# Re-timing of start-up loads, second-batch key projections, the output projection and the first two experts' gate products in a fused attention and mixture-of-experts block

A Trainium2 kernel in raw Bass, reviewed for correctness before it was run.

## The reference

~~~python
import numpy as np
import jax
import jax.numpy as jnp
def _softmax(x, axis=-1):
    return jax.nn.softmax(x, axis=axis)
def _gelu(x):
    return jax.nn.gelu(x, approximate=True)
def _silu(x):
    return jax.nn.silu(x)
def _sigmoid(x):
    return jax.nn.sigmoid(x)
def _layernorm(x, axis=-1, eps=1e-05):
    m = jnp.mean(x, axis=axis, keepdims=True)
    v = jnp.var(x, axis=axis, keepdims=True)
    return (x - m) / jnp.sqrt(v + eps)
def _scatter_add(tgt, idx, src, axis=0):
    return tgt.at[idx].add(src)
def _segment_sum(src, seg, n):
    return jax.ops.segment_sum(src, seg, n)
kernel_name = 'mk_flamingo_gated_d1_seqx_r8_7691e2'
def setup_inputs(seed: int=0):
    np.random.seed(seed)
    _w = jnp.asarray
    def _rec_inputs():
        import jax
        import jax.numpy as jnp
        _rk = jax.random.key(seed)
        x = -0.0002928 + 1 * jax.random.normal(jax.random.fold_in(_rk, 1), (8, 56, 128), jnp.float32)
        _lenS = 56 - jax.random.randint(jax.random.fold_in(_rk, 7), (8,), 0, max(1, 56 // 4) + 1, jnp.int32)
        _lenS2 = 1500 - jax.random.randint(jax.random.fold_in(_rk, 8), (8,), 0, max(1, 1500 // 4) + 1, jnp.int32)
        _ctx_1024P = jax.random.normal(jax.random.fold_in(_rk, 11), (8, 16, 128), jnp.float32)
        _ctx_1024c = jax.random.dirichlet(jax.random.fold_in(_rk, 511), 0.3 * jnp.ones((16,), jnp.float32), (8, 1500))
        _ctx_1024t = jnp.einsum('bsk,bkd->bsd', _ctx_1024c, _ctx_1024P)
        _ctx_1024t = _ctx_1024t * jax.lax.rsqrt(jnp.mean(jnp.square(_ctx_1024t)) + 1e-12) * 0.953939
        ctx_1024 = 2.81802e-05 + 1.00001 * (_ctx_1024t + 0.3 * jax.random.normal(jax.random.fold_in(_rk, 611), (8, 1500, 128), jnp.float32))
        _g = jax.random.normal(jax.random.fold_in(_rk, 9001), (2, 1), jnp.float32)
        _g = jnp.sign(_g) * jnp.maximum(jnp.abs(_g), 1.0) + (_g == 0) * 1.0
        g_xattn = _g[0]
        g_ffn = _g[1]
        return (x, ctx_1024, g_xattn, g_ffn)
    x, ctx_1024, g_xattn, g_ffn = _rec_inputs()
    def _L0_xattn_setup():
        import jax, jax.numpy as jnp
        import numpy as np
        D_MODEL = 128
        N_HEADS = 16
        HEAD_DIM = D_MODEL // N_HEADS
        key = jax.random.key(seed)
        k1, k2, k3, k4, k5, k6 = jax.random.split(key, 6)
        B, T_q, T_kv = (4, 128, 512)
        s = 1.0 / np.sqrt(D_MODEL)
        return {'query': jax.random.normal(k1, (B, T_q, D_MODEL), dtype=jnp.float32), 'kv_source': jax.random.normal(k2, (B, T_kv, D_MODEL), dtype=jnp.float32), 'w_q': jax.random.normal(k3, (D_MODEL, D_MODEL), dtype=jnp.float32) * s, 'w_k': jax.random.normal(k4, (D_MODEL, D_MODEL), dtype=jnp.float32) * s, 'w_v': jax.random.normal(k5, (D_MODEL, D_MODEL), dtype=jnp.float32) * s, 'w_o': jax.random.normal(k6, (D_MODEL, D_MODEL), dtype=jnp.float32) * s}
    _L0_xattn_all = _L0_xattn_setup()
    _L0_xattn_in = {k: v for k, v in _L0_xattn_all.items() if k in ('w_q', 'w_k', 'w_v', 'w_o')}
    del _L0_xattn_all
    def _L0_ffn_setup():
        import jax, jax.numpy as jnp
        import numpy as np
        H = 128
        F = 512
        E = 8
        TOP_K = 2
        B, S = (1, 256)
        key = jax.random.key(seed)
        k0, k1, k2, k3 = jax.random.split(key, 4)
        hidden_states = jax.random.normal(k0, (B, S, H), dtype=jnp.float32)
        gate_w = jax.random.normal(k1, (E, H), dtype=jnp.float32) * 0.02
        gate_up_w = jax.random.normal(k2, (E, 2 * F, H), dtype=jnp.float32) * 0.02
        down_w = jax.random.normal(k3, (E, H, F), dtype=jnp.float32) * 0.02
        return {'hidden_states': hidden_states, 'gate_w': gate_w, 'gate_up_w': gate_up_w, 'down_w': down_w}
    _L0_ffn_all = _L0_ffn_setup()
    _L0_ffn_in = {k: v for k, v in _L0_ffn_all.items() if k in ('gate_w', 'gate_up_w', 'down_w')}
    del _L0_ffn_all
    return {'x': x, 'ctx_1024': ctx_1024, 'g_xattn': g_xattn, 'g_ffn': g_ffn, 'L0_xattn_w_q': _L0_xattn_in['w_q'], 'L0_xattn_w_k': _L0_xattn_in['w_k'], 'L0_xattn_w_v': _L0_xattn_in['w_v'], 'L0_xattn_w_o': _L0_xattn_in['w_o'], 'L0_ffn_gate_w': _L0_ffn_in['gate_w'], 'L0_ffn_gate_up_w': _L0_ffn_in['gate_up_w'], 'L0_ffn_down_w': _L0_ffn_in['down_w']}
def reference(x, ctx_1024, g_xattn, g_ffn, L0_xattn_w_q, L0_xattn_w_k, L0_xattn_w_v, L0_xattn_w_o, L0_ffn_gate_w, L0_ffn_gate_up_w, L0_ffn_down_w):
    import jax
    import jax.numpy as jnp
    def _L0_xattn_ref(query, kv_source, w_q, w_k, w_v, w_o):
        import jax, jax.numpy as jnp
        import numpy as np
        D_MODEL = 128
        N_HEADS = 16
        HEAD_DIM = D_MODEL // N_HEADS
        B, T_q, _ = query.shape
        T_kv = kv_source.shape[1]
        q = (query @ w_q.T).reshape(B, T_q, N_HEADS, HEAD_DIM)
        k = (kv_source @ w_k.T).reshape(B, T_kv, N_HEADS, HEAD_DIM)
        v = (kv_source @ w_v.T).reshape(B, T_kv, N_HEADS, HEAD_DIM)
        scale = HEAD_DIM ** (-0.5)
        attn = jax.nn.softmax(jnp.einsum('bqhd,bkhd->bhqk', q, k) * scale, axis=-1)
        out = jnp.einsum('bhqk,bkhd->bqhd', attn, v).reshape(B, T_q, D_MODEL)
        return out @ w_o.T
    def _L0_ffn_ref(hidden_states, gate_w, gate_up_w, down_w):
        import jax, jax.numpy as jnp
        import numpy as np
        H = 128
        F = 512
        E = 8
        TOP_K = 2
        B, S = (1, 256)
        b, s, h = hidden_states.shape
        x = hidden_states.reshape(-1, h)
        router_logits = x @ gate_w.T
        probs = jax.nn.softmax(router_logits.astype(jnp.float32), axis=-1)
        topw, sel = jax.lax.top_k(probs, TOP_K)
        topw = topw / jnp.sum(topw, axis=-1, keepdims=True)
        topw = topw.astype(x.dtype)
        combine = jnp.sum(jax.nn.one_hot(sel, E, dtype=x.dtype) * topw[..., None], axis=1)
        gu = jnp.einsum('th,efh->etf', x, gate_up_w)
        gate, up = (gu[..., :F], gu[..., F:])
        hact = up * jax.nn.gelu(gate, approximate=False)
        expert_out = jnp.einsum('etf,ehf->eth', hact, down_w)
        out = jnp.einsum('eth,te->th', expert_out, combine)
        return out.reshape(b, s, h)
    x = x + jnp.tanh(g_xattn[0]) * _L0_xattn_ref(_layernorm(x, axis=-1), ctx_1024, L0_xattn_w_q, L0_xattn_w_k, L0_xattn_w_v, L0_xattn_w_o)
    x = x + jnp.tanh(g_ffn[0]) * _L0_ffn_ref(_layernorm(x, axis=-1), L0_ffn_gate_w, L0_ffn_gate_up_w, L0_ffn_down_w)
    return x
_drawn_inputs = setup_inputs
def setup_inputs(seed=0):
    import zlib
    import numpy as np
    out = dict(_drawn_inputs(seed))
    spreads = {}
    factors = {'L0_ffn_gate_w': 8.0, 'L0_ffn_gate_up_w': 7.562, 'L0_ffn_down_w': 7.538}
    for name, (base, spread) in spreads.items():
        noise = np.random.default_rng([zlib.crc32(name.encode()), seed]).standard_normal(out[name].shape)
        drawn = base * np.exp(spread * noise) if base else spread * noise
        out[name] = jnp.asarray(drawn.astype(out[name].dtype))
    for name, factor in factors.items():
        out[name] = (out[name] * factor).astype(out[name].dtype)
    return out
~~~

## The kernel before

This version passed the check below.

Parts that the change does not touch are left out, as marked.

~~~python
from contextlib import ExitStack
import concourse.bass as bass
from concourse import mybir
B, TQ, D = 8, 56, 128
TK = 1500
H, HD = 16, 8
E, F = 8, 512
EPS = 1e-5
SCALE = HD ** -0.5
TOK = B * TQ
NR = 4
RT = TOK // NR
KT = -(-TK // 128)
LAST = TK - 128 * (KT - 1)
KPAD = 128 * KT
NCH = 3
CK = 512
PARTS = [(0, CK), (CK, TK - CK)]
G, GC = 4, 4 * TQ
NP, PC = 8, 2 * TQ
SC = H * TQ
VP = 17
VW = VP * (NP - 1) + 32
HP = NP // 2
MR = 96
KR = MR + 2 * HP
MOVES = 16 * 3
NU = 2 * B
RUN = 4
RUNS = KT // RUN
FIRST_EXP = 3
FIRST_NORM = 3
UM = NCH * HP
AHEAD = UM // 2
RING = UM + 3
RING0 = UM + AHEAD + 3
TAIL = 7
NB = 3
FT = F // 128
OWN = (NR - 1) * RT
COMB_MADE = 11
def chunk(n):
    return CK * n, min(CK, TK - CK * n)
def max_product(n, first):
    if first and n < HP:
        return n, 0
# ... lines 47 to 49 left out
def flamingo_block(nc, x, ctxT, g_attn, g_ffn, wqT, wkT, wvT, wo, gwT, guT, dnT, out):
    f32, f32r = mybir.dt.float32, mybir.dt.float32r
    ALU, ACT, AX = mybir.AluOpType, mybir.ActivationFunctionType, mybir.AxisListType
    with ExitStack() as stack:
        def sb(name, shape, dt=f32):
            return stack.enter_context(nc.sbuf_tensor(name, shape, dt))
        def pb(name, shape):
            return stack.enter_context(nc.psum_tensor(name, shape, f32))
        def sem(name):
            return stack.enter_context(nc.semaphore(name))
# ... lines 60 to 113 left out
        GATE, UP, DOWN = range(3)
# ... lines 115 to 125 left out
        yT = o_flat[:, 2 * TOK:3 * TOK]
        blank = k_full[:, 0:CK]
        q_full = [k_full[64:MR, CK * (g - 1):CK * (g - 1) + TOK] for g in (2, 3)]
        score_ps = pb("score_ps", [128, 3, 512])
        max_ps = pb("max_ps", [128, 3, 512])
        o_ps = pb("o_ps", [128, 512])
        misc_ps = pb("misc_ps", [128, 512])
        q_banks = [max_ps[:, 0, :], max_ps[:, 1, :], o_ps[:, :], misc_ps[:, :]]
        token_banks = [misc_ps[:, D * r:D * r + D] for r in range(NR)]
        xT_ps = max_ps[:, 1, :]
        gate_banks = [score_ps[:, 0, :], score_ps[:, 1, :]]
        up_banks = [score_ps[:, 2, :], misc_ps[:, :], max_ps[:, 2, :]]
        out_banks = gate_banks + up_banks[0:2]
        x_loaded, wo_loaded, ffn_loaded, g_loaded = map(sem, ("x_loaded", "wo_loaded", "ffn_loaded", "g_loaded"))
        wk_loaded, wq_loaded, wv_loaded = map(sem, ("wk_loaded", "wq_loaded", "wv_loaded"))
        ctx_begun = [sem("ctx_begun0"), sem("ctx_begun1")]
        ctx_loaded = [sem("ctx_loaded0"), sem("ctx_loaded1")]
        kx_begun = [sem("kx_begun0"), sem("kx_begun1")]
        kx_loaded = [[sem(f"kx_loaded{u}{g}") for g in range(2)] for u in range(4)]
        consts, mask_ready, select_all, cleared, pool_step = map(sem, ("consts", "mask_ready", "select_all", "cleared", "pool_step"))
        scratch_ready = sem("scratch_ready")
        var_ready, rstd_ready, xn_ready, xT_done, xT_saved = map(sem, ("var_ready", "rstd_ready", "xn_ready", "xT_done", "xT_saved"))
        q_done, q_high_saved, q_low_saved, q_full_saved, q_rest_saved = map(
            sem, ("q_done", "q_high_saved", "q_low_saved", "q_full_saved", "q_rest_saved"))
        k_done, k_saved, k_low_saved = map(sem, ("k_done", "k_saved", "k_low_saved"))
# ... lines 151 to 192 left out
        def move_keys(eng, par, h, g, part, landed):
            start, size = part
            r = 32 * (2 * h + g)
            for row, src in ((0, k_high), (1, k_low), (2, k_high)):
                eng.dma_start(kx[32 * row:32 * row + 32, 2 * par + h, g, start:start + size].bitcast(f32),
                              src[r:r + 32, par, start:start + size].bitcast(f32)).then_inc(landed, 16)
        @block.sync
        def _(sp):
            def move_unit(par, h):
                for g in range(2):
                    move_keys(sp, par, h, g, (0, TK), kx_loaded[2 * par + h][g])
            sp.dma_start(x_sb[:, :, :], x).then_inc(x_loaded, 16)
            sp.dma_start(wk_sb[:, :], wkT).then_inc(wk_loaded, 16)
            sp.dma_start(ctx_sb[:, 0, 0:CK], ctxT[0][:, 0:CK]).then_inc(ctx_begun[0], 16)
            sp.dma_start(ctx_sb[:, 0, CK:2 * CK], ctxT[0][:, CK:2 * CK]).then_inc(ctx_begun[1], 16)
            sp.dma_start(ctx_sb[:, 0, 2 * CK:TK], ctxT[0][:, 2 * CK:TK]).then_inc(ctx_loaded[0], 16)
            sp.dma_start(ctx_sb[:, 1, 0:TK], ctxT[1]).then_inc(ctx_loaded[1], 16)
            sp.wait_ge(k_low_saved, 1)
            for g in range(2):
                move_keys(sp, 0, 0, g, PARTS[0], kx_begun[g])
            sp.wait_ge(k_low_saved, NCH)
            for g in range(2):
                move_keys(sp, 0, 0, g, PARTS[1], kx_loaded[0][g])
            move_unit(0, 1)
            sp.wait_ge(v_done, NCH)
            sp.dma_start(ctx_sb[:, 0, 0:TK], ctxT[2]).then_inc(ctx_loaded[0], 16)
            sp.wait_ge(k_low_saved, 2 * NCH)
            move_unit(1, 0)
            move_unit(1, 1)
            sp.dma_start(wo_sb[:, :, :], wo).then_inc(wo_loaded, 16)
            def body(i, par, ctx_next=True):
                b = batch(i, par)
                if ctx_next:
                    sp.wait_ge(v_done, NCH * (b + 2))
                    sp.dma_start(ctx_sb[:, 1 - par, 0:TK], ctxT[b + 3]).then_inc(ctx_loaded[1 - par], 16)
                sp.wait_ge(k_low_saved, NCH * (b + 3))
                sp.wait_ge(scores_done, KT * (2 * b + 1))
                move_unit(par, 0)
                sp.wait_ge(scores_done, KT * (2 * b + 2))
                move_unit(par, 1)
                load_expert(b)
            def load_expert(e):
                sp.dma_start(gu_sb[:, e, :], guT[:, e, :]).then_inc(ffn_loaded, 16)
                sp.dma_start(dn_sb[:, e, :, :], dnT[:, e, :, :]).then_inc(ffn_loaded, 16)
            with sp.Fori(0, 2) as i:
                body(i, 0)
# ... lines 239 to 241 left out
            for e in range(B - 2, E):
                load_expert(e)
            sp.wait_ge(out_ready, NR)
            sp.dma_start(out, out_sb[:, :, :]).then_inc(stored, 16)
            sp.wait_ge(stored, 16)
        @block.gpsimd
        def _(pool):
# ... lines 249 to 315 left out
            ones_rows(3)
            def normalise(i, par, h, turn=RING + RUN):
                u = unit(i, par, h)
                half = "p (s c) -> p s c"
                pool.wait_ge(max_taken, ring(u, turn) + 1)
                nc.gpsimd.tensor_tensor(o_norm[:, i, 2 * h:2 * h + 2, par, :],
                                        o_sb[:, PC * h:PC * h + PC].rearrange(half, s=2),
                                        inv_den[:, PC * h:PC * h + PC].rearrange(half, s=2), ALU.mult
                                        ).then_inc(o_norm_ready, 1)
            def body(i, par):
                b = batch(i, par)
# ... lines 327 to 335 left out
            with pool.Fori(0, B // 2 - 1) as i:
                body(i, 0)
                body(i, 1)
            pool.wait_ge(scores_done, KT * (NU - 4) + 1)
            stage(B - 1, 1, 1)
            normalise(3, 0, 0)
            def weights_rest(kind, e, par, made):
                pool.wait_ge(weights_high, made)
                nc.gpsimd.tensor_tensor(weight_parts[:, kind, par, 1, :], weights_of(kind, e),
                                        weight_parts[:, kind, par, 0, :].bitcast(f32), ALU.subtract
                                        ).then_inc(weights_low, 1)
            def split_weights(kind, e, made):
                nc.gpsimd.tensor_copy(weight_parts[:, kind, e, 0, :], weights_of(kind, e)).then_inc(weights_high, 1)
                weights_rest(kind, e, e, made)
            def select(e, par):
                nc.gpsimd.tensor_copy(expert_now[:, par, :], expert_sel[:, e, :].bitcast(f32)).then_inc(select_ready, 1)
            pool.wait_ge(ffn_loaded, 16 * (1 + 2 * E))
            pool.wait_ge(scores_done, KT * (NU - 2))
            split_weights(GATE, 0, 1)
            normalise(3, 0, 1)
            pool.wait_ge(nm_step, 3 * NU)
            split_weights(GATE, 1, 2)
            pool.wait_ge(var_ready, 2)
# ... lines 359 to 378 left out
                e = batch(i, par)
                pool.wait_ge(up_done, FT * e + 1)
                select(e + 1, 1 - par)
                weights_rest(UP, e + 1, 1 - par, e + 16)
            with pool.Fori(0, 2) as i:
                expert(i, 0)
                expert(i, 1)
            expert(2, 0)
            last_expert(2, 1)
            last_expert(3, 0)
        @block.scalar
        def _(act):
            act.dma_start(wq_sb[:, :, :], wqT).then_inc(wq_loaded, 16)
            act.dma_start(wv_sb[:, :], wvT).then_inc(wv_loaded, 16)
            act.dma_start(gates[:, 0:1], g_attn.partition_broadcast(128)).then_inc(g_loaded, 16)
            act.dma_start(gates[:, 1:2], g_ffn.partition_broadcast(128)).then_inc(g_loaded, 16)
            act.dma_start(gw_sb[:, :], gwT).then_inc(ffn_loaded, 16)
            act.wait_ge(scratch_ready, 1)
            nc.scalar.activation(scratch[:, :], scratch[:, :], ACT.Exp).then_inc(exp_done, FIRST_EXP)
            def k_copy(b, par, n, bank, whole=True):
                start, size = chunk(n)
                act.wait_ge(k_done, NCH * b + n + 1)
                nc.scalar.activation(k_high[:, par, start:start + size], bank[:, 0:size], ACT.Copy
                                     ).then_inc(k_saved, 1 if whole else 2)
                if whole:
                    nc.scalar.activation(k_full[:, start:start + size], bank[:, 0:size], ACT.Copy).then_inc(k_saved, 1)
            def keys_moved(i, par):
                for h in range(2):
                    for g in range(2):
                        act.wait_ge(kx_loaded[2 * par + h][g], MOVES * (i + 1))
            def v_copy(b, par, n):
                act.wait_ge(v_done, 3 * b + n + 1)
                dst = v_sb[:, par, 4 * n:4 * n + 4, 0:VP * NP].rearrange("k t (p c) -> k t p c", p=NP)[:, :, :, 0:16]
                src = misc_ps[:, :].rearrange("k (t p c) -> k t p c", t=4, p=NP)
                nc.scalar.activation(dst, src, ACT.Copy).then_inc(v_saved, 1)
            def exp_tile(i, par, h, t):
                act.wait_ge(scores_done, KT * unit(i, par, h) + t + 1)
                nc.scalar.activation(probs[:, (KT * h + t) % 8, :], score_ps[:, t % 3, 0:SC // 2],
                                     ACT.Exp, scale=SCALE).then_inc(exp_done, 1)
            def o_copy(i, par, h):
                u = unit(i, par, h)
                act.wait_ge(o_norm_ready, u + FIRST_NORM - 1)
                act.wait_ge(pv_done, RUNS * (u + 1))
                nc.scalar.activation(o_sb[:, PC * h:PC * h + PC], o_ps[:, PC * h:PC * h + PC], ACT.Copy
                                     ).then_inc(o_saved, 1)
            def q_copy(g):
                act.wait_ge(q_done, g + 1)
                nc.scalar.activation(q_parts[:, g, :], q_banks[g][0:MR, 0:TOK], ACT.Copy).then_inc(q_high_saved, 1)
            k_copy(0, 0, 0, score_ps[:, 0, :], whole=False)
            act.wait_ge(xT_done, 1)
            nc.scalar.activation(xnT[:, :], misc_ps[:, 0:TOK], ACT.Copy).then_inc(xT_saved, 1)
            k_copy(0, 0, 1, score_ps[:, 1, :], whole=False)
# ... lines 431 to 435 left out
            for g in (2, 3):
                nc.scalar.activation(q_full[g - 2], q_banks[g][64:MR, 0:TOK], ACT.Copy).then_inc(q_full_saved, 1)
            act.wait_ge(cleared, 2)
            for n in range(NCH):
                v_copy(0, 0, n)
            act.wait_ge(g_loaded, 32)
            nc.scalar.activation(tanh_g[:, :], gates[:, :], ACT.Tanh).then_inc(tanh_ready, 1)
            act.wait_ge(q_rest_saved, 2)
            for n in range(NCH):
                k_copy(1, 1, n, score_ps[:, n, :])
            v_copy(1, 1, 0)
            def evacuate(i, par, h, c):
# ... lines 448 to 450 left out
                elif h == 1 and c == 2:
                    act.wait_ge(pv_done, RUNS * (2 * b + 1) + 1)
                    v_copy(b + 2, par, 0)
                else:
                    if h == 0:
                        keys_moved(i, par)
                    k_copy(b + 2, par, (c + 1) % NCH, misc_ps)
            def attention(i, par, h, jobs=(0, 1, 2)):
                for c in range(RUNS):
                    for t in range(RUN * c, RUN * c + RUN):
# ... lines 461 to 471 left out
            for t in range(KT):
                exp_tile(3, 1, 0, t)
            for t in range(KT):
                exp_tile(3, 1, 1, t)
                if t == 2:
                    o_copy(3, 1, 0)
            o_copy(3, 1, 1)
            act.wait_ge(xT_done, 2)
            nc.scalar.activation(xnT[:, 0:OWN], xT_ps[:, 0:OWN], ACT.Copy).then_inc(xT_saved, 1)
            nc.scalar.activation(x_high[:, 0:OWN], xT_ps[:, 0:OWN], ACT.Copy).then_inc(xT_saved, 1)
            def weights_copy(kind, e, par):
                nc.scalar.activation(weight_parts[:, kind, par, 0, :], weights_of(kind, e), ACT.Copy).then_inc(weights_high, 1)
            def gelu(e, par, j):
                act.wait_ge(gate_done, FT * e + j + 1)
                nc.scalar.activation(gelu_sb[:, par, j, :], gate_banks[j % 2][:, 0:TOK], ACT.Gelu).then_inc(gelu_ready, 1)
            act.wait_ge(ffn_loaded, 16 * (1 + 2 * E))
            act.wait_ge(xT_done, 3)
            nc.scalar.activation(xnT[:, OWN:TOK], xT_ps[:, OWN:TOK], ACT.Copy).then_inc(xT_saved, 1)
            nc.scalar.activation(x_high[:, OWN:TOK], xT_ps[:, OWN:TOK], ACT.Copy).then_inc(xT_saved, 1)
            act.wait_ge(router_step, 2)
            nc.scalar.activation(pr[:, :, :], logits[:, :, :], ACT.Exp).then_inc(logits_exp, 1)
            nc.scalar.activation(scratch[:, :], tanh_g[:, 0:1], ACT.Gelu)
            act.wait_ge(pv_done, RUNS * NU)
            for n in range(2 * FT):
                if n == FT:
                    weights_copy(GATE, 2, 0)
                gelu(n // FT, n // FT, n % FT)
            act.wait_ge(combT_done, 1)
            nc.scalar.activation(combT, max_ps[0:16, 1, 0:TOK], ACT.Copy).then_inc(combT_saved, 1)
            def expert(i, par, split_gate=True):
                e = batch(i, par)
                def next_gelu(j):
                    gelu(e + 2, par, j)
                for j in range(FT):
                    act.wait_ge(hact_full, FT * e + j + 1)
                    nc.scalar.activation(hact_parts[:, j, 0, :], hact[:, j, :], ACT.Copy).then_inc(hact_high, 1)
                    if j == 1:
                        next_gelu(0)
                weights_copy(UP, e + 1, 1 - par)
# ... lines 511 to 522 left out
            weights_copy(UP, E - 1, 1)
            act.wait_ge(down_done, E * FT)
            nc.scalar.activation(yT, o_ps[:, 0:TOK], ACT.Copy).then_inc(y_saved, 1)
        @block.vector
        def _(dve):
            ln = [0]
            def layer_norm(src, turn, first, end, between=None):
                for r in range(first, end):
                    nc.vector.bn_stats(stats[:, r, :], src[:, r, :]).then_inc(ln_step, 1)
# ... lines 532 to 535 left out
                    ln[0] += 1
                dve.wait_ge(ln_step, ln[0])
                nc.vector.tensor_scalar(var_eps[:, first:end], mean_var[:, first:end, 1], EPS, None, ALU.add
                                        ).then_inc(var_ready, 1)
                if between:
                    between()
                dve.wait_ge(rstd_ready, turn)
                for r in range(first, end):
                    nc.vector.tensor_scalar(xn[:, r, :], src[:, r, :], mean_var[:, r, 0:1], rstd[:, r:r + 1],
                                            ALU.subtract, ALU.mult).then_inc(xn_ready, 1)
            def attended(turn, first, end):
                for r in range(first, end):
                    dve.wait_ge(wo_done, turn - 1)
                    nc.vector.scalar_tensor_tensor(x1[:, r, :], token_banks[r][0:RT, :], tanh_g[0:RT, 0:1],
                                                   x_sb[:, r, :], ALU.mult, ALU.add).then_inc(x1_ready, 1)
                dve.wait_ge(x1_ready, end)
                layer_norm(x1, turn, first, end)
            def k_rest(b, n, bank):
                start, size = chunk(n)
                dve.wait_ge(k_saved, 2 * (NCH * b + n + 1))
                nc.vector.tensor_tensor(k_low[:, 0, start:start + size], bank[:, 0:size],
                                        k_high[:, 0, start:start + size].bitcast(f32), ALU.subtract
                                        ).then_inc(k_low_saved, 1)
            def take_max(turn, bank, n, first=False, turns=1):
                p, c = max_product(n, first)
                size = chunk(c)[1]
                dve.wait_ge(max_done, turn + 1)
                nc.vector.reduce_max(part_max[:, p, c:c + 1], max_ps[0:PC, bank, 0:size],
                                     AX.X).then_inc(max_taken, turns)
            def negate_max(v, taken):
# ... lines 566 to 572 left out
                dve.wait_ge(nm_step, 3 * v + 3)
            def max_rows(turn, bank, par, h, turns=1):
                dve.wait_ge(max_done, turn + 1)
                dst = qx[MR:KR, par, 2 * h:2 * h + 2, :].rearrange("r g (p c) -> r (g p) c", p=2)
                full = [2 * HP, HP, PC]
                nc.vector.tensor_tensor(dst, bc(max_ps[0:2 * HP, bank, 0:PC].unsqueeze(1), full),
                                        bc(pair_mask[:, :].unsqueeze(2), full), ALU.mult).then_inc(max_taken, turns)
            def invert(u, h, turn, bank):
                dve.wait_ge(o_norm_ready, u + FIRST_NORM - 1)
                dve.wait_ge(max_done, turn + 1)
                nc.vector.reciprocal(inv_den[:, PC * h:PC * h + PC], max_ps[:, bank, 0:PC]).then_inc(max_taken, 1)
            nc.vector.memset(blank, 0.0).then_inc(blank_ready, 1)
            nc.vector.memset(scratch[:, :], 0.0).then_inc(scratch_ready, 1)
            nc.vector.memset(ctx_sb[:, 0, TK:KPAD], 0.0).then_inc(o_norm_ready, 1)
            nc.vector.memset(ctx_sb[:, 1, TK:KPAD], 0.0).then_inc(o_norm_ready, FIRST_NORM - 1)
            nc.vector.memset(o_sb[:, PC:2 * PC], 1.0).then_inc(o_saved, 1)
            values = v_sb[:, :, :, 0:VP * NP].rearrange("k a t (p c) -> k (a t) p c", p=NP)
# ... lines 590 to 618 left out
            for n in range(2, AHEAD):
                take_max(UM + 1 + n, (1 + n) % 3, n, turns=3 if n == AHEAD - 1 else 1)
            def attention(i, par, h, after=True):
                u = unit(i, par, h)
                for n in range(RUN):
# ... lines 624 to 647 left out
            invert(NU - 1, 1, ring(NU - 2, TAIL + 2), (TAIL + 2) % 3)
            dve.wait_ge(max_taken, ring(NU - 2, TAIL + 2) + 1)
            nc.vector.tensor_tensor(o_norm[:, NR - 1, 2:4, 1, :], o_sb[:, PC:2 * PC].rearrange("p (s c) -> p s c", s=2),
                                    inv_den[:, PC:2 * PC].rearrange("p (s c) -> p s c", s=2), ALU.mult
# ... lines 652 to 745 left out
        def _(pe):
# ... lines 747 to 756 left out
            def scores(i, par, h, t, rows=0):
                if t == 0:
                    pe.wait_ge(max_taken, rows)
                    pe.wait_ge(kx_ones, 2 * par + h + 1)
                pe.wait_ge(exp_done, KT * unit(i, par, h) + t + FIRST_EXP - 2)
                m = 128 if t < KT - 1 else LAST
                for g in range(2):
                    last = nc.tensor.matmul(score_ps[0:m, t % 3, GC * g:GC * g + GC],
                                            kx[0:KR, 2 * par + h, g, 128 * t:128 * t + m],
                                            qx[0:KR, par, 2 * h + g, :], start=True, stop=True)
                last.then_inc(scores_done, 1)
            def next_bank(turn):
                pe.wait_ge(max_taken, turn - 2)
            def max_scores(i, par, h, n, turn, bank, first=False, turns=1):
                v, slot = unit(i, par, h), 2 * par + h
                p, c = max_product(n, first)
# ... lines 773 to 782 left out
            def attend(i, par, h, q):
# ... lines 784 to 787 left out
                for t in range(RUN * q, RUN * q + RUN):
                    m = 128 if t < KT - 1 else LAST
                    for j in range(HP):
                        p = HP * h + j
                        last = nc.tensor.matmul(o_ps[32 * j:32 * j + 32, PC * h:PC * h + PC],
                                                v_sb[0:m, par, t, VP * p:VP * p + 32],
                                                probs[0:m, (KT * h + t) % 8, PC * j:PC * j + PC],
                                                start=(t == 0), stop=(t == KT - 1), skip_group_check=True)
                last.then_inc(pv_done, 1)
            def transpose_max(v, turn, bank, turns=1):
                pe.wait_ge(nm_step, 3 * (v + 1))
                next_bank(turn)
                nc.tensor.matmul(max_ps[0:2 * HP, bank, 0:PC],
                                 neg_max_parts[:, :, :].bitcast(f32).rearrange("t a p -> t (a p)"),
                                 ident[0:PC, 0:PC], start=True, stop=True).then_inc(max_done, turns)
            def denominators(u, h, turn, bank):
                pe.wait_ge(o_saved, u + 2)
                next_bank(turn)
                nc.tensor.matmul(max_ps[:, bank, 0:PC], den_sel[:, :], o_sb[:, PC * h:PC * h + PC], start=True, stop=True
                                 ).then_inc(max_done, 1)
            def project(i, par, h, c):
                b = batch(i, par)
                if h == 0 and c < 2:
# ... lines 811 to 823 left out
            for _ in range(3):
                nc.tensor.matmul(misc_ps[:, :], blank[:, 0:128], blank, start=True, stop=True)
            pe.wait_ge(wk_loaded, 16)
            pe.wait_ge(ctx_begun[0], 16)
            k_project(0, 0, 0, score_ps[:, 0, :])
            pe.wait_ge(ident_ready, 1)
            for r in range(NR):
                pe.wait_ge(xn_ready, r + 1)
                last = nc.tensor.matmul(misc_ps[:, RT * r:RT * r + RT], xn[:, r, :], ident[0:RT, 0:RT],
                                        start=True, stop=True)
            last.then_inc(xT_done, 1)
            pe.wait_ge(ctx_begun[1], 16)
            k_project(0, 0, 1, score_ps[:, 1, :])
# ... lines 837 to 849 left out
            for n in range(UM):
                if n < HP and n % 2 == 0:
                    pe.wait_ge(kx_begun[n // 2], MOVES)
                if n >= HP and n % 4 == 0:
                    pe.wait_ge(kx_loaded[0][n // 8], MOVES)
                max_scores(0, 0, 0, n, n, n % 3, first=True)
                if n in (2, 4, 6):
                    if n == 2:
                        pe.wait_ge(q_full_saved, 2)
                    else:
                        pe.wait_ge(v_saved, n // 2 - 1)
                    v_project(0, n // 2 - 1)
                if n in (7, 9, 11):
                    if n == 7:
                        pe.wait_ge(ctx_loaded[1], 16)
                        pe.wait_ge(k_low_saved, NCH)
                    k_project(1, 1, n // 2 - 3, score_ps[:, n // 2 - 3, :])
            max_scores(0, 0, 1, 0, UM, 0)
            max_scores(0, 0, 1, 1, UM + 1, 1)
            pe.wait_ge(v_saved, NCH)
            v_project(1, 0)
            transpose_max(0, UM + 2, 2)
            for n in range(2, AHEAD):
                max_scores(0, 0, 1, n, UM + 1 + n, (1 + n) % 3, turns=3 if n == AHEAD - 1 else 1)
            pe.wait_ge(k_saved, 4 * NCH)
            pe.wait_ge(consts, 1)
            def attention(i, par, h, rows, jobs=(0, 1, 2), after=True):
                u = unit(i, par, h)
                u1, u2 = ahead(i, par, h, 1), ahead(i, par, h, 2)
                def next_max(n, turn):
                    max_scores(*u1, n, ring(u, turn), turn % 3)
                def later_max(n, turn):
                    if after:
                        max_scores(*u2, n, ring(u, turn), turn % 3)
                def job(c):
                    if c in jobs:
                        project(i, par, h, c)
                scores(i, par, h, 0, rows)
                next_max(6, 0)
                scores(i, par, h, 1)
                next_max(7, 1)
                scores(i, par, h, 2)
                next_max(8, 2)
                scores(i, par, h, 3)
                next_max(9, 3)
                denominators(u - 1, 1 - h, ring(u, RUN), RUN % 3)
                job(0)
                attend(i, par, h, 0)
                scores(i, par, h, 4)
# ... lines 899 to 904 left out
                later_max(1, 8)
                job(1)
                if after:
                    transpose_max(u + 1, ring(u, 9), 0, turns=2)
                else:
                    transpose_max(u + 1, ring(u, TAIL), TAIL % 3)
                attend(i, par, h, 1)
                for t in range(2 * RUN, KT):
                    scores(i, par, h, t)
                    later_max(t - 6, t + 3)
                job(2)
                attend(i, par, h, 2)
            def project_out(first, end):
                for r in range(first, end):
                    for n in range(4):
                        last = nc.tensor.matmul(token_banks[r][0:RT, :], o_norm[:, r, n, :, :].rearrange("p b c -> p (b c)"),
                                                wo_sb[:, n, :], start=(n == 0), stop=(n == 3))
                last.then_inc(wo_done, 1)
            def transpose_tokens(first, end, ready):
                for r in range(first, end):
                    pe.wait_ge(xn_ready, ready + r + 1)
                    last = nc.tensor.matmul(xT_ps[:, RT * r:RT * r + RT], xn[:, r, :], ident[0:RT, 0:RT],
                                            start=True, stop=True)
                last.then_inc(xT_done, 1)
            def rows_of(i, par, h):
                return ring(unit(i, par, h) - 1, 9) + 1
            with pe.Fori(0, B // 2 - 1) as i:
                for par in range(2):
                    for h in range(2):
                        attention(i, par, h, rows_of(i, par, h))
            attention(3, 0, 0, rows_of(3, 0, 0), jobs=(0, 1))
            attention(3, 0, 1, rows_of(3, 0, 1), jobs=())
            pe.wait_ge(v_saved, NCH * B)
            pe.wait_ge(wo_loaded, 16)
            pe.wait_ge(o_norm_ready, FIRST_NORM + 2 * (B - 2))
            project_out(0, NR - 1)
            def last_scores(h, first, end):
                for t in range(first, end):
                    scores(3, 1, h, t, rows_of(3, 1, 0) if h == 0 else ring(NU - 2, TAIL) + 1)
            def last_max(n, turn):
                max_scores(3, 1, 1, n, ring(NU - 2, turn), turn % 3)
            def keep_warm(times):
                for _ in range(times):
                    nc.tensor.matmul(o_ps[:, 0:128], den_sel[:, :], den_sel[:, :], start=True, stop=True)
            for t in range(RUN):
                last_scores(0, t, t + 1)
                last_max(6 + t, t)
            denominators(NU - 3, 1, ring(NU - 2, RUN), RUN % 3)
# ... lines 953 to 972 left out
            last_scores(1, 11, KT)
            attend(3, 1, 1, 2)
            denominators(NU - 1, 1, ring(NU - 2, TAIL + 2), (TAIL + 2) % 3)
            def route(first, end):
                for r in range(first, end):
                    nc.tensor.matmul(max_ps[0:RT, 2, E * r:E * r + E], xnT[:, RT * r:RT * r + RT], gw_sb[:, :],
                                     start=True, stop=True).then_inc(logits_done, 1)
            keep_warm(2)
            pe.wait_ge(xT_saved, 2)
            pe.wait_ge(ffn_loaded, 16 * (1 + 2 * E))
            pe.wait_ge(max_taken, ring(NU - 2, TAIL + 1) + 1)
            route(0, NR - 1)
            pe.wait_ge(o_norm_ready, FIRST_NORM + NU)
            project_out(NR - 1, NR)
            keep_warm(6)
            transpose_tokens(NR - 1, NR, NR)
            pe.wait_ge(xT_saved, 4)
            route(NR - 1, NR)
            def product3(out, w_high, w_low, high, low, start=True, stop=True):
                nc.tensor.matmul(out, w_high, high, start=start, stop=False, skip_group_check=True)
                nc.tensor.matmul(out, w_high, low, start=False, stop=False, skip_group_check=True)
                return nc.tensor.matmul(out, w_low, high, start=False, stop=stop, skip_group_check=True)
            def parts(kind, par, j):
                return [weight_parts[:, kind, par, s, 128 * j:128 * j + 128] for s in range(2)]
            def gate(par, j):
                product3(gate_banks[j % 2][:, 0:TOK], *parts(GATE, par, j), x_high, x_low).then_inc(gate_done, 1)
            def spread_weight(e, par):
                pe.wait_ge(select_ready, e)
                pe.wait_ge(combT_saved, 1)
                nc.tensor.matmul(max_ps[:, par, 0:TOK], expert_now[:, par, :], combT, start=True, stop=True
                                 ).then_inc(bc_done, 1)
            def spread_first():
                pe.wait_ge(router_step, COMB_MADE)
                for r in range(NR):
                    last = nc.tensor.matmul(max_ps[:, 0, RT * r:RT * r + RT], bc(comb[:, r, 0:1], [RT, 128]),
                                            ident[0:RT, 0:RT], start=True, stop=True)
                last.then_inc(bc_done, 1)
            pe.wait_ge(x_split, 2)
            for n in range(2 * FT):
                if n % FT == 0:
                    pe.wait_ge(weights_low, n // FT + 1)
                if n >= 2:
                    pe.wait_ge(gelu_ready, n - 1)
                gate(n // FT, n % FT)
                if n == 1:
                    keep_warm(6)
                if n == 4:
                    spread_first()
            pe.wait_ge(comb_ready, 1)
            for r in range(NR):
                last = nc.tensor.matmul(max_ps[0:16, 1, RT * r:RT * r + RT],
                                        comb_parts[:, r, :, :].bitcast(f32).rearrange("t a e -> t (a e)"),
                                        ident[0:RT, 0:RT], start=True, stop=True)
            last.then_inc(combT_done, 1)
            pe.wait_ge(zeros_ready, 1)
            nc.tensor.matmul(o_ps[:, 0:TOK], zeros, x_high, start=True, stop=False, skip_group_check=True)
            def up(e, par, j):
                if j >= NB:
                    pe.wait_ge(hact_full, FT * e + j - NB + 1)
                product3(up_banks[j % NB][:, 0:TOK], *parts(UP, par, j), x_expert_high[:, par, :],
                         x_expert_low[:, par, :]).then_inc(up_done, 1)
            def expert(i, par):
                e = batch(i, par)
                def next_gate(j):
                    pe.wait_ge(gelu_ready, FT * (e + 2) + j - 1)
                    gate(par, j)
                def down(j):
# ... lines 1040 to 1043 left out
                pe.wait_ge(xe_ready, tokens)
                pe.wait_ge(weights_low, made)
                for j in range(FT):
                    up(e, par, j)
                pe.wait_ge(weights_low, 3 * e + 5)
                for j in range(FT):
                    next_gate(j)
# ... lines 1051 to 1060 left out
            for e in (E - 2, E - 1):
                pe.wait_ge(xe_ready, e + 1)
                pe.wait_ge(weights_low, 2 * E - 1 + e)
                for j in range(FT):
                    up(e, e % 2, j)
# ... lines 1066 to 1073 left out
def kernel(x, ctx_1024, g_xattn, g_ffn, L0_xattn_w_q, L0_xattn_w_k, L0_xattn_w_v, L0_xattn_w_o,
# ... lines 1075 to 1078 left out
    layout = np.ascontiguousarray
    def heads_apart(rows):
        blocks = np.zeros((4, 32, 4, D), np.float32)
        for s in range(2):
# ... lines 1083 to 1087 left out
    arrays = {
# ... lines 1089 to 1092 left out
        "wqT": layout(np.tile(np.asarray(L0_xattn_w_q).T.reshape(D, G, 1, 32), (1, 1, 3, 1)).reshape(D, G, MR)),
# ... lines 1094 to 1102 left out
    args = [nc.dram_tensor(f"in_{n}", a.shape, f32, kind="ExternalInput").ap() for n, a in arrays.items()]
    result = nc.dram_tensor("out_0", (RT, NR, D), f32, kind="ExternalOutput").ap()
# ... lines 1105 to 1108 left out
~~~

## The change

The change removes idle time at several points without changing the arithmetic. Small loads are redistributed between the SP and Activation queues so that the key weights arrive alongside the context, and the second batch's key projections move later in the first maximum pass. The output projection of the first three token groups becomes three jobs inside unit 13's attention, each signalling `wo_done` separately. Expert 0's four gate products get four PSUM banks so that they can run without waiting for the Gelu, and expert 2's gate weights are copied after both experts' Gelus.

~~~diff
--- before.py
+++ after.py
@@ -134,8 +134,9 @@
         token_banks = [misc_ps[:, D * r:D * r + D] for r in range(NR)]
         xT_ps = max_ps[:, 1, :]
         gate_banks = [score_ps[:, 0, :], score_ps[:, 1, :]]
         up_banks = [score_ps[:, 2, :], misc_ps[:, :], max_ps[:, 2, :]]
+        first_banks = gate_banks + up_banks[0:2]
         out_banks = gate_banks + up_banks[0:2]
         x_loaded, wo_loaded, ffn_loaded, g_loaded = map(sem, ("x_loaded", "wo_loaded", "ffn_loaded", "g_loaded"))
         wk_loaded, wq_loaded, wv_loaded = map(sem, ("wk_loaded", "wq_loaded", "wv_loaded"))
         ctx_begun = [sem("ctx_begun0"), sem("ctx_begun1")]
@@ -201,13 +202,15 @@
             def move_unit(par, h):
                 for g in range(2):
                     move_keys(sp, par, h, g, (0, TK), kx_loaded[2 * par + h][g])
             sp.dma_start(x_sb[:, :, :], x).then_inc(x_loaded, 16)
-            sp.dma_start(wk_sb[:, :], wkT).then_inc(wk_loaded, 16)
             sp.dma_start(ctx_sb[:, 0, 0:CK], ctxT[0][:, 0:CK]).then_inc(ctx_begun[0], 16)
             sp.dma_start(ctx_sb[:, 0, CK:2 * CK], ctxT[0][:, CK:2 * CK]).then_inc(ctx_begun[1], 16)
             sp.dma_start(ctx_sb[:, 0, 2 * CK:TK], ctxT[0][:, 2 * CK:TK]).then_inc(ctx_loaded[0], 16)
             sp.dma_start(ctx_sb[:, 1, 0:TK], ctxT[1]).then_inc(ctx_loaded[1], 16)
+            sp.dma_start(gates[:, 0:1], g_attn.partition_broadcast(128)).then_inc(g_loaded, 16)
+            sp.dma_start(gates[:, 1:2], g_ffn.partition_broadcast(128)).then_inc(g_loaded, 16)
+            sp.dma_start(gw_sb[:, :], gwT).then_inc(ffn_loaded, 16)
             sp.wait_ge(k_low_saved, 1)
             for g in range(2):
                 move_keys(sp, 0, 0, g, PARTS[0], kx_begun[g])
             sp.wait_ge(k_low_saved, NCH)
@@ -387,13 +390,11 @@
             last_expert(2, 1)
             last_expert(3, 0)
         @block.scalar
         def _(act):
+            act.dma_start(wk_sb[:, :], wkT).then_inc(wk_loaded, 16)
             act.dma_start(wq_sb[:, :, :], wqT).then_inc(wq_loaded, 16)
             act.dma_start(wv_sb[:, :], wvT).then_inc(wv_loaded, 16)
-            act.dma_start(gates[:, 0:1], g_attn.partition_broadcast(128)).then_inc(g_loaded, 16)
-            act.dma_start(gates[:, 1:2], g_ffn.partition_broadcast(128)).then_inc(g_loaded, 16)
-            act.dma_start(gw_sb[:, :], gwT).then_inc(ffn_loaded, 16)
             act.wait_ge(scratch_ready, 1)
             nc.scalar.activation(scratch[:, :], scratch[:, :], ACT.Exp).then_inc(exp_done, FIRST_EXP)
             def k_copy(b, par, n, bank, whole=True):
                 start, size = chunk(n)
@@ -480,23 +481,24 @@
             nc.scalar.activation(xnT[:, 0:OWN], xT_ps[:, 0:OWN], ACT.Copy).then_inc(xT_saved, 1)
             nc.scalar.activation(x_high[:, 0:OWN], xT_ps[:, 0:OWN], ACT.Copy).then_inc(xT_saved, 1)
             def weights_copy(kind, e, par):
                 nc.scalar.activation(weight_parts[:, kind, par, 0, :], weights_of(kind, e), ACT.Copy).then_inc(weights_high, 1)
-            def gelu(e, par, j):
+            def gelu(e, par, j, banks=gate_banks):
                 act.wait_ge(gate_done, FT * e + j + 1)
-                nc.scalar.activation(gelu_sb[:, par, j, :], gate_banks[j % 2][:, 0:TOK], ACT.Gelu).then_inc(gelu_ready, 1)
+                nc.scalar.activation(gelu_sb[:, par, j, :], banks[j % len(banks)][:, 0:TOK], ACT.Gelu).then_inc(gelu_ready, 1)
             act.wait_ge(ffn_loaded, 16 * (1 + 2 * E))
             act.wait_ge(xT_done, 3)
             nc.scalar.activation(xnT[:, OWN:TOK], xT_ps[:, OWN:TOK], ACT.Copy).then_inc(xT_saved, 1)
             nc.scalar.activation(x_high[:, OWN:TOK], xT_ps[:, OWN:TOK], ACT.Copy).then_inc(xT_saved, 1)
             act.wait_ge(router_step, 2)
             nc.scalar.activation(pr[:, :, :], logits[:, :, :], ACT.Exp).then_inc(logits_exp, 1)
             nc.scalar.activation(scratch[:, :], tanh_g[:, 0:1], ACT.Gelu)
             act.wait_ge(pv_done, RUNS * NU)
-            for n in range(2 * FT):
-                if n == FT:
-                    weights_copy(GATE, 2, 0)
-                gelu(n // FT, n // FT, n % FT)
+            for j in range(FT):
+                gelu(0, 0, j, first_banks)
+            for j in range(FT):
+                gelu(1, 1, j)
+            weights_copy(GATE, 2, 0)
             act.wait_ge(combT_done, 1)
             nc.scalar.activation(combT, max_ps[0:16, 1, 0:TOK], ACT.Copy).then_inc(combT_saved, 1)
             def expert(i, par, split_gate=True):
                 e = batch(i, par)
@@ -544,9 +546,9 @@
                     nc.vector.tensor_scalar(xn[:, r, :], src[:, r, :], mean_var[:, r, 0:1], rstd[:, r:r + 1],
                                             ALU.subtract, ALU.mult).then_inc(xn_ready, 1)
             def attended(turn, first, end):
                 for r in range(first, end):
-                    dve.wait_ge(wo_done, turn - 1)
+                    dve.wait_ge(wo_done, r + 1)
                     nc.vector.scalar_tensor_tensor(x1[:, r, :], token_banks[r][0:RT, :], tanh_g[0:RT, 0:1],
                                                    x_sb[:, r, :], ALU.mult, ALU.add).then_inc(x1_ready, 1)
                 dve.wait_ge(x1_ready, end)
                 layer_norm(x1, turn, first, end)
@@ -858,13 +860,13 @@
                         pe.wait_ge(q_full_saved, 2)
                     else:
                         pe.wait_ge(v_saved, n // 2 - 1)
                     v_project(0, n // 2 - 1)
-                if n in (7, 9, 11):
-                    if n == 7:
+                if n in (8, 10, 11):
+                    if n == 8:
                         pe.wait_ge(ctx_loaded[1], 16)
                         pe.wait_ge(k_low_saved, NCH)
-                    k_project(1, 1, n // 2 - 3, score_ps[:, n // 2 - 3, :])
+                    k_project(1, 1, (n - 7) // 2, score_ps[:, (n - 7) // 2, :])
             max_scores(0, 0, 1, 0, UM, 0)
             max_scores(0, 0, 1, 1, UM + 1, 1)
             pe.wait_ge(v_saved, NCH)
             v_project(1, 0)
@@ -872,19 +874,20 @@
             for n in range(2, AHEAD):
                 max_scores(0, 0, 1, n, UM + 1 + n, (1 + n) % 3, turns=3 if n == AHEAD - 1 else 1)
             pe.wait_ge(k_saved, 4 * NCH)
             pe.wait_ge(consts, 1)
-            def attention(i, par, h, rows, jobs=(0, 1, 2), after=True):
+            def attention(i, par, h, rows, jobs=(0, 1, 2), after=True, job=None):
                 u = unit(i, par, h)
                 u1, u2 = ahead(i, par, h, 1), ahead(i, par, h, 2)
                 def next_max(n, turn):
                     max_scores(*u1, n, ring(u, turn), turn % 3)
                 def later_max(n, turn):
                     if after:
                         max_scores(*u2, n, ring(u, turn), turn % 3)
-                def job(c):
-                    if c in jobs:
-                        project(i, par, h, c)
+                if job is None:
+                    def job(c):
+                        if c in jobs:
+                            project(i, par, h, c)
                 scores(i, par, h, 0, rows)
                 next_max(6, 0)
                 scores(i, par, h, 1)
                 next_max(7, 1)
@@ -913,13 +916,13 @@
                     scores(i, par, h, t)
                     later_max(t - 6, t + 3)
                 job(2)
                 attend(i, par, h, 2)
-            def project_out(first, end):
-                for r in range(first, end):
-                    for n in range(4):
-                        last = nc.tensor.matmul(token_banks[r][0:RT, :], o_norm[:, r, n, :, :].rearrange("p b c -> p (b c)"),
-                                                wo_sb[:, n, :], start=(n == 0), stop=(n == 3))
+            def project_out(r, normalised):
+                pe.wait_ge(o_norm_ready, normalised)
+                for n in range(4):
+                    last = nc.tensor.matmul(token_banks[r][0:RT, :], o_norm[:, r, n, :, :].rearrange("p b c -> p (b c)"),
+                                            wo_sb[:, n, :], start=(n == 0), stop=(n == 3))
                 last.then_inc(wo_done, 1)
             def transpose_tokens(first, end, ready):
                 for r in range(first, end):
                     pe.wait_ge(xn_ready, ready + r + 1)
@@ -932,13 +935,11 @@
                 for par in range(2):
                     for h in range(2):
                         attention(i, par, h, rows_of(i, par, h))
             attention(3, 0, 0, rows_of(3, 0, 0), jobs=(0, 1))
-            attention(3, 0, 1, rows_of(3, 0, 1), jobs=())
             pe.wait_ge(v_saved, NCH * B)
             pe.wait_ge(wo_loaded, 16)
-            pe.wait_ge(o_norm_ready, FIRST_NORM + 2 * (B - 2))
-            project_out(0, NR - 1)
+            attention(3, 0, 1, rows_of(3, 0, 1), job=lambda c: project_out(c, FIRST_NORM + 4 * (c + 1)))
             def last_scores(h, first, end):
                 for t in range(first, end):
                     scores(3, 1, h, t, rows_of(3, 1, 0) if h == 0 else ring(NU - 2, TAIL) + 1)
             def last_max(n, turn):
@@ -981,22 +982,22 @@
             pe.wait_ge(xT_saved, 2)
             pe.wait_ge(ffn_loaded, 16 * (1 + 2 * E))
             pe.wait_ge(max_taken, ring(NU - 2, TAIL + 1) + 1)
             route(0, NR - 1)
-            pe.wait_ge(o_norm_ready, FIRST_NORM + NU)
-            project_out(NR - 1, NR)
-            keep_warm(6)
+            project_out(NR - 1, FIRST_NORM + NU)
+            keep_warm(9)
             transpose_tokens(NR - 1, NR, NR)
+            keep_warm(2)
             pe.wait_ge(xT_saved, 4)
             route(NR - 1, NR)
             def product3(out, w_high, w_low, high, low, start=True, stop=True):
                 nc.tensor.matmul(out, w_high, high, start=start, stop=False, skip_group_check=True)
                 nc.tensor.matmul(out, w_high, low, start=False, stop=False, skip_group_check=True)
                 return nc.tensor.matmul(out, w_low, high, start=False, stop=stop, skip_group_check=True)
             def parts(kind, par, j):
                 return [weight_parts[:, kind, par, s, 128 * j:128 * j + 128] for s in range(2)]
-            def gate(par, j):
-                product3(gate_banks[j % 2][:, 0:TOK], *parts(GATE, par, j), x_high, x_low).then_inc(gate_done, 1)
+            def gate(par, j, banks=gate_banks):
+                product3(banks[j % len(banks)][:, 0:TOK], *parts(GATE, par, j), x_high, x_low).then_inc(gate_done, 1)
             def spread_weight(e, par):
                 pe.wait_ge(select_ready, e)
                 pe.wait_ge(combT_saved, 1)
                 nc.tensor.matmul(max_ps[:, par, 0:TOK], expert_now[:, par, :], combT, start=True, stop=True
@@ -1007,17 +1008,16 @@
                     last = nc.tensor.matmul(max_ps[:, 0, RT * r:RT * r + RT], bc(comb[:, r, 0:1], [RT, 128]),
                                             ident[0:RT, 0:RT], start=True, stop=True)
                 last.then_inc(bc_done, 1)
             pe.wait_ge(x_split, 2)
-            for n in range(2 * FT):
-                if n % FT == 0:
-                    pe.wait_ge(weights_low, n // FT + 1)
-                if n >= 2:
-                    pe.wait_ge(gelu_ready, n - 1)
-                gate(n // FT, n % FT)
-                if n == 1:
-                    keep_warm(6)
-                if n == 4:
+            pe.wait_ge(weights_low, 1)
+            for j in range(FT):
+                gate(0, j, first_banks)
+            pe.wait_ge(weights_low, 2)
+            for j in range(FT):
+                pe.wait_ge(gelu_ready, j + 1 if j < 2 else FT + j - 1)
+                gate(1, j)
+                if j == 1:
                     spread_first()
             pe.wait_ge(comb_ready, 1)
             for r in range(NR):
                 last = nc.tensor.matmul(max_ps[0:16, 1, RT * r:RT * r + RT],
~~~

## The check

The check is the build for the chip, then a run in the instruction-level simulator with its race detector on. The run must end, and the outputs must be finite and agree with the reference within bounds. The ways it can end:

A. it passes
B. a data race: two accesses to the same memory (SBUF, PSUM or DRAM) that nothing orders, a PSUM bank conflict among them
C. a semaphore race: a wait that different increments can meet, or an increment or clear that is not ordered with a wait and can change what the wait sees
D. deadlock or hang: instructions wait on each other for ever, whether the build finds the cycle, the simulator stops, or the run times out
E. NaN or inf turns up in an output or on the way
F. wrong values: finite, but they differ from the reference by more than the check allows
G. a read of memory that was never written or still holds another tile's data, or an access out of bounds
H. the build refuses the kernel: no space, an operand or instruction that the hardware rules do not allow, or a check of the builder such as low-precision accumulation
I. the chip stops the program with an error

## The review, before the run

**Output projection, `wo_done` and `misc_ps`.** This place deserves the least trust. `token_banks` are four column ranges of the single bank `misc_ps`. DVE may now read group r once `wo_done` reaches r + 1, while PE could still be writing a later group in that bank. Before, one increment covered all three groups. The PSUM page says a TensorE write and a VectorE read on one bank and quadrant collide even at disjoint columns.

- What must order them is DVE's own program. `attended(2, ...)` needs `rstd_ready`.
- Pool appears to make that after `pool.wait_ge(var_ready, 2)`, which follows `pool.wait_ge(nm_step, 3 * NU)`.
- So `negate_max` of unit 15 must precede `attended` in DVE's stream, or the old kernel would have deadlocked.
- That negation needs products 6 to 11, which PE issues as `last_max` after attention(3,0,1), hence after `project_out(2)`. The `max_done` chain therefore separates the reads from all three writes.
- Group 3: PE has passed `xT_saved >= 2`, so the reads of groups 0 to 2 are over. DVE waits for `wo_done >= 4`, and four calls give four increments.

**`project_out` inputs.** Group r holds units 4r to 4r+3, so its thresholds are 3 + 4(r+1) = 7, 11, 15, and 19 for the last. The two memsets give the initial 3. Unit 11's denominators belong to attention 12, so 15 is reachable before job(2) of attention 13. `wo_loaded` is waited for first.

**`misc_ps` before job 0.** `v_saved >= 24` now precedes attention(3,0,1). The last value projection is job 1 of attention(3,0,0), and ACT's copy of it needs only unit 12's work. There is no cycle, and no copy still reads the bank.

**Four gate banks.** Expert 0 uses `score_ps` 0, 1, 2 and `misc_ps`.
- The final `attend` follows all the exps, so the score banks are free.
- `x_split` depends on the last `xn`, hence on DVE's read of `token_banks[3]`.
- Expert 1 waits for `gelu_ready` at 1, 2, 5, 6. These cover gelu(0,0), gelu(0,1), gelu(1,0) and gelu(1,1), the readers of the banks it overwrites.
- `up(0, ...)` reuses `score_ps[2]` and `misc_ps`. PE has already seen 6, so gelu(0,2) and gelu(0,3) are done.
- Expert 2's gates wait for 7 and 8, which match gelu(1,2) and gelu(1,3).

**Moved `weights_copy(GATE, 2, 0)`.** It runs after gate_done 8, so expert 0's slot is no longer read. ACT still issues it before `combT` and before UP 1. The visible counts fit UP e at 3e + 3 up to expert 6. A cycle would need Pool to supply a router step for `spread_first` after waiting for this copy. Pool's middle lines are not shown; the router steps look like DVE work. Some doubt remains here for D and C.

**Key projections.** n = 8, 10, 11 give chunks 0, 1, 2. The context and `k_low_saved` waits move with the first. PE may run three turns ahead of the maxima, so DVE would have to block on the first of these chunks before turn 5, on the second before turn 7 or on the third before turn 8 to deadlock. `k_low` is still being moved for batch 0 then, so that is implausible.

**Loads.** `wk_loaded` 16, `g_loaded` 32 and the `ffn_loaded` total 16(1 + 2E) keep their sums. Only full totals are awaited in the shown code.

**Smaller points.** Rebinding the `job` parameter conditionally is legal Python. The extra `keep_warm` calls write `o_ps` after the last denominators, whose `o_saved` wait ended all copies. PSUM groups close before the next start in the same bank and quadrant. The arithmetic is unchanged, and no new buffer is read unwritten.

Chances: A 80%, B 7%, C 4%, D 5%, E 0.5%, F 2%, G 0.5%, H 0.7%, I 0.3%.
Forecast: A.

## The result

The version passed the check. It also gave the right result on a Trainium2 chip.

## An earlier try

An earlier version of this change failed with a data race:

~~~text
PsumBankConflict: PSUM bank conflict (core 0): PE WRITE(max_ps) and the earlier DVE READ(max_ps) both use PSUM bank 4, partitions 0-31, and nothing orders them: the earlier instruction is DVE instruction #46 and engine PE is only synchronized with DVE instructions through #45. Two engines may not access one 2048-byte PSUM bank within the same 32-partition quadrant at the same time, reads included and whether or not their bytes overlap (here partitions 0-111 on DVE and 0-111 on PE): the bank is one single-ported RAM per partition and the hardware does not arbitrate. On trn2 the NEFF runs to completion and NRT reports TRAINIUM_NC_ERROR_TYPE_PSUM_COLLISION (NRT_EXEC_COMPLETED_WITH_ERR, code 1004), a colliding read can return corrupted data and a colliding Activation or DVE write is mostly dropped; measured for every pairing of a PE write, an Activation read or write and a DVE read or write in one block, clean across quadrants and across banks. Order the two with a semaphore wait, or put them on different banks. (neuron-cc's scheduler fences such pairs, in a pass concourse does not run; Tile serializes the accesses to each PSUM bank.)
[cut]
~~~

From that version to this one:

~~~diff
--- before.py
+++ after.py
@@ -610,20 +610,20 @@
             q_rest(1)
             k_rest(0, 2, score_ps[:, 2, :])
             dve.wait_ge(mask_ready, 1)
             dve.wait_ge(q_low_saved, 2)
             block_diagonal(nc.vector, 0, 0, 0).then_inc(qx_ready, 1)
             for n in range(UM):
                 take_max(n, n % 3, n, first=True)
             negate_max(0, UM)
             take_max(UM, 0, 0)
+            take_max(UM + 1, 1, 1)
             max_rows(UM + 2, 2, 0, 0)
-            take_max(UM + 1, 1, 1)
             for n in range(2, AHEAD):
                 take_max(UM + 1 + n, (1 + n) % 3, n, turns=3 if n == AHEAD - 1 else 1)
             def attention(i, par, h, after=True):
                 u = unit(i, par, h)
                 for n in range(RUN):
                     take_max(ring(u, n), n % 3, AHEAD + n)
                 invert(u - 1, 1 - h, ring(u, RUN), RUN % 3)
                 for n in (5, 6):
                     take_max(ring(u, n), n % 3, AHEAD + n - 1)
~~~

## Which parts matter

Each of these was run through the same check:

- the change without its part at lines 917 to 940 (from `def project_out(first, end):`) of the kernel before: was refused by the build ("IndexError: list index out of range /   line 1107, in kernel: flamingo_block(nc, *args, result) /   line 747, in flamingo_block: @block.tensor")
- the change without its part at lines 985 to 1019 (from `pe.wait_ge(o_norm_ready, FIRST_NORM + NU)`) of the kernel before: gave wrong values ("output 0 (8, 56, 128): relative error 2.327e-01 (under 2e-2 is asked for); farthest at (6, 9, 76): -1.0593066215515137 for -19.06575584411621")

## Why

The change keeps the PSUM bank reuses traced below behind waits that are not met before the last reader is done. It also keeps the bank lists of PE and ACT identical. Two kinds of run decide points below; the rest is read from the code and agrees with a pass under the race detector.

**The `max_ps` ring.** `next_bank(turn)` waits for `max_taken >= turn - 2`, which frees a bank only if DVE takes the turns in order.
- The twelve first products bring `max_taken` to 12, and `take_max(UM, 0, 0)` brings it to 13.
- In this version `take_max(UM + 1, 1, 1)` makes 14 and `max_rows(UM + 2, 2, 0, 0)` makes 15.
- PE's turn 16 (n = 3, bank (1 + 3) % 3 = 1) waits for 14, so the bank's reader is done.

The earlier try put `max_rows` first, so 14 came from a read of bank 2 while `take_max` still had to read bank 1. That fits the report: PSUM bank 4 is `max_ps` index 1 if `score_ps` holds banks 0 to 2, and partitions 0-111 are `PC` = 112. Swapping the two calls is the only difference between the versions, so that run decides it.

**Gate banks of expert 0.** PE writes `banks[j % len(banks)]` and ACT reads the same expression, both with `first_banks`. The run with the old PE tail kept ACT on four banks and put PE back on two. ACT's Gelus for j = 2 and 3 then read `score_ps[:, 2, :]` and `misc_ps`, which PE had not filled with gates. The result was "relative error 2.327e-01".

**Reuse by expert 1.** The wait is `j + 1 if j < 2 else FT + j - 1`, which gives 1, 2, 5, 6. These are exactly the Gelus that last read the bank being overwritten. Carrying `j + 1` on to 3 and 4 for j = 2 and 3 would let PE overwrite expert 1's own first gates before their Gelus (not run). Having waited for 6, PE may also reuse `score_ps[2]` and `misc_ps` for `up`.

**`misc_ps` before the gates.** `transpose_tokens(NR - 1, NR, NR)` waits for `xn_ready` at 8. DVE raises that after reading `token_banks[3]`, so the read precedes expert 0's fourth gate.

**`project_out`.** Thresholds 7, 11, 15 and 19 match four units per token group after the initial 3. Four calls raise `wo_done` to 4, and `dve.wait_ge(wo_done, r + 1)` matches call by call. Taken alone, the old `turn - 1` would be met by one call for groups 0 to 2 (turn 2) and, if group 3's turn is 3, by two calls for group 3, before `project_out(NR - 1, FIRST_NORM + NU)` has run (not run). The run with the old definition failed in the build because `project_out(3, 19)` indexed `token_banks` past its four entries. It shows only that definition and calls belong together, and nothing about ordering.

That groups 0 to 2 are not read while PE still writes the same bank rests on DVE taking the unit 15 maxima that PE issues as `last_max` (from product 6 on) before `attended`. Those products follow `project_out(2)` on PE; products 0 to 5 of unit 15 are issued inside unit 13's attention, before it. The DVE lines are left out, so the race-free pass is the evidence.

**Key projections.** `(n - 7) // 2` turns 8, 10, 11 into 0, 1, 2. The old `n // 2 - 3` would give 1, 2, 2 (not run). DVE takes all twelve maxima in a plain loop, so none of them waits for these chunks.

**Loads.** Totals stay at 16, 32 and 16(1 + 2E).

**Not settled.** The interleaving of `weights_high` between Pool and ACT after `weights_copy(GATE, 2, 0)` moved, and the makers of `router_step` and `x_split`, lie in omitted lines. No run left out the load moves, the `wo_done` wait, the ACT hunk or the key-projection hunk alone.

## On a chip

The version also gave the right result on a Trainium2 chip. A right result at one chip's timing does not by itself prove every PSUM ordering, because two unordered accesses need not overlap in a given run. A run without an error is no proof either: the Trainium skill, page "PSUM — Partial Sum Buffer", says that near the edge of an overlap a colliding read can return wrong data without the error being raised. The ordering claim therefore rests on the race detector and the waits in the code.

## The review in hindsight

The forecast was right. The deciding steps were the counts: `gelu_ready` at 1, 2, 5, 6 against the reader of each reused bank, and `wo_done` and `o_norm_ready` threshold by threshold. The run with the old PE tail confirms that agreement between `first_banks` on PE and on ACT carries the values.

Two places were weaker. For the moved key projections the review ended with "so that is implausible", which is a likelihood and not an order. The hunk printed with the earlier try closes it: DVE runs `for n in range(UM): take_max(n, n % 3, n, first=True)` without a break.

For `misc_ps` before expert 0's gates, the review went through `x_split`, whose maker is not shown. The visible `pe.wait_ge(xn_ready, ready + r + 1)` in `transpose_tokens` gives the same order directly.

The order of `take_max` and `max_rows` that broke the earlier try was not discussed. Those lines were left out and the change under review does not touch them.

## What to carry to other kernels

When a counting semaphore frees the banks of a ring, the consumer must take the turns in the order of the producer's count. Swapping two takes leaves the total right and can still free the wrong bank, as the earlier try showed. When a producer moves to a different set of banks, check that each consumer uses the same list and index rule, since a mismatch gave finite wrong values here. When one increment is split into several, recount every wait on that semaphore, and ask whether the finer signal now lets a reader into a bank that is still being written.
